# A change to a kernel

A Trainium2 kernel in raw Bass. Each change is traced through the code before it is run; then its result is given, and at the end why.

## The inputs

From the reference program:

~~~python
kernel_name = 'mk_xattn_seq_d2_seqx_r2_98df86'
~~~

The reference program's inputs, by name, type and shape:

~~~text
x: float32 [16, 256, 512]
ctx_1024: float32 [16, 256, 512]
mask_BxSxS2_bk0: bool [16, 256, 256]
L0_xattn_qn_w: float32 [512]
L0_xattn_qn_b: float32 [512]
L0_xattn_cn_w: float32 [512]
L0_xattn_cn_b: float32 [512]
L0_xattn_n2_w: float32 [512]
L0_xattn_n2_b: float32 [512]
L0_xattn_q_w: float32 [512, 512]
L0_xattn_kv_w: float32 [512, 1024]
L0_xattn_proj_w: float32 [512, 512]
L0_xattn_proj_b: float32 [512]
L0_xattn_fc1_w: float32 [512, 2048]
L0_xattn_fc1_b: float32 [2048]
L0_xattn_fc2_w: float32 [2048, 512]
L0_xattn_fc2_b: float32 [512]
L1_xattn_Wq1: float32 [16, 512, 32]
L1_xattn_Wk1: float32 [16, 512, 32]
L1_xattn_Wv1: float32 [16, 512, 32]
L1_xattn_Wq2: float32 [16, 512, 32]
L1_xattn_Wk2: float32 [16, 512, 32]
L1_xattn_Wv2: float32 [16, 512, 32]
L1_xattn_ln1_g: float32 [512]
L1_xattn_ln1_b: float32 [512]
L1_xattn_ln2_g: float32 [512]
L1_xattn_ln2_b: float32 [512]
L1_xattn_ln3_g: float32 [512]
L1_xattn_ln3_b: float32 [512]
L1_xattn_fc1_w: float32 [512, 512]
L1_xattn_fc1_b: float32 [512]
L1_xattn_fc2_w: float32 [512, 512]
L1_xattn_fc2_b: float32 [512]
~~~

## The kernel

This version passes the check below. Parts that the changes do not touch are left out, as marked.

~~~python
import math
from contextlib import ExitStack
import numpy as np
import concourse.bass as bass
from concourse import mybir
F32 = mybir.dt.float32
F32R = mybir.dt.float32r
BF16 = mybir.dt.bfloat16
I32 = mybir.dt.int32
U8 = mybir.dt.uint8
ALU = mybir.AluOpType
ACT = mybir.ActivationFunctionType
AX_X = mybir.AxisListType.X
P = 128
B, S, C = 16, 256, 512
# ... lines 16 to 18 left out
HC = P // DH
# ... lines 20 to 98 left out
OPENING, OPENED, ROOM = "opening", "opened", "room"
# ... lines 100 to 114 left out
def attention_phase(nc, kind, x_src, ctx_src, mask_src, dst, mats, vecs, common, last):
# ... lines 116 to 118 left out
    NP = 4 if two else 2
# ... lines 120 to 286 left out
    def sync(sp):
        def load_rows(b, first=False):
            if not first:
# ... lines 290 to 292 left out
                else:
                    hold(sp, s["t_ps"], NP * b, s)
# ... lines 295 to 304 left out
        def rows_by_quads(b):
            if not isinstance(b, int) or b > 2:
                hold(sp, s["t_ps"], NP * (b - 1) + 2, s)
# ... lines 308 to 313 left out
        def rows_to_see(b):
            hold(sp, s["x_seen"], b, s)
            if isinstance(b, int) and b <= 2:
                sp.wait_ge(s["t_ps"], NP * b)
# ... lines 318 to 325 left out
        def context_to_mask(b):
            hold(sp, s["t_ps"], NP * b, s)
            sp.dma_start(c_in[:], tokens(ctx_src, b)).then_inc(s["c_loaded"], IT)
        def normed_by_quads(b):
# ... lines 330 to 332 left out
            hold(sp, s["t_ps"], NP * b, s)
# ... lines 334 to 367 left out
        if causal:
            sp.wait_ge(last["t_lo"], KC * MLP_TURNS)
# ... lines 370 to 402 left out
        def turn(b, prev=True, nxt=True, after=True, late=True):
            ending = cross and not nxt
            if ending and b == B - 1:
                sp.wait_ge(s["t_ps"], NP * B)
# ... lines 407 to 429 left out
            elif after:
# ... lines 431 to 439 left out
        yield from turn(0, prev=False, late=False)
        yield from turn(1, late=False)
# ... lines 442 to 448 left out
        yield from turn(B, nxt=False, after=False)
# ... lines 450 to 455 left out
    def gpsimd(pool):
# ... lines 457 to 493 left out
        def gain(b, k):
            hold(pool, s["t_ps"], NP * b + k + 1, s)
# ... lines 496 to 501 left out
        def turned_hi(b, k):
            if k % 2 == 0 and not (isinstance(b, int) and b == 0):
                pool.wait_ge(*((s["qk_ps"], KC * b) if k else (s["x_left"], b)))
            hold(pool, s["t_act"], NP * b + k + 1, s)
# ... lines 506 to 545 left out
        def last_norm(b):
# ... lines 547 to 550 left out
            for t in range(TT):
                ins = pool.tensor_scalar(y[:, t], (y if cross else res)[:, t], minus_mean[i][:, t:t + 1],
                                         rstd[i][:, t:t + 1], ALU.add, ALU.mult)
                ins.then_inc(s["normed"], 1)
            pool.wait_ge(s["normed"], TT * b)
# ... lines 556 to 566 left out
        def turn(b, prev=True, cur=True, nxt=True):
            if masked_ctx:
                if nxt:
                    normalise(b + 1)
                elif cur:
# ... lines 572 to 574 left out
                if nxt and not prev:
                    for k in range(NP):
                        gain(b + 1, k)
                        turned_hi(b + 1, k)
                elif nxt:
# ... lines 580 to 638 left out
        if masked_ctx:
# ... lines 640 to 650 left out
            for k in range(NP):
# ... lines 652 to 672 left out
        yield from turn(0, prev=False)
# ... lines 674 to 681 left out
        yield from turn(B, cur=False, nxt=False)
# ... lines 683 to 685 left out
    def scalar(act):
# ... lines 687 to 691 left out
        def turned(b, k):
            act.wait_ge(s["t_ps"], NP * b + k + 1)
            if masked_ctx:
                at = 2 * (k // 2)
                for i in range(2):
                    ch = 2 * (k % 2) + i
                    ins = act.activation(t32[k // 2][:, k % 2, i, :], turned_rows(b, k)[:, i], ACT.Identity,
                                         scale=wcol[:, at, ch:ch + 1], bias=wcol[:, at + 1, ch:ch + 1])
                ins.then_inc(s["t_act"], 1)
                return
            if causal and k == 1 and (not isinstance(b, int) or b > 0):
                act.wait_ge(s["v_ps"], 2 * b)
            to = (xT if k < 2 else cT)[0][:, 2 * (k % 2):2 * (k % 2) + 2, :]
            act.activation(to, turned_rows(b, k), ACT.Copy).then_inc(s["t_hi"], 1)
        def qk(b, c):
# ... lines 707 to 710 left out
            elif cross:
# ... lines 712 to 765 left out
        def relu(b, p):
            act.wait_ge(s["f1_ps"], 2 * (b - 1) + p + 1)
            act.wait_ge(s["bias_done"], 1)
# ... lines 769 to 842 left out
        def causal_turn(b, prev, cur, nxt):
# ... lines 844 to 856 left out
            elif prev:
# ... lines 858 to 937 left out
            elif cur:
# ... lines 939 to 1105 left out
    def vector(dve):
# ... lines 1107 to 1115 left out
        def turn_over(b, k):
            if masked_ctx:
                if k % 2 == 0:
                    dve.wait_ge(s[f"quads_loaded{k // 2}"], LOADS * b)
                dve.wait_ge(s["t_lo"], NP * (b - 1) + k + 1)
                dve.transpose(turned_rows(b, k).rearrange("p c (a j) -> p c a j", j=QUAD),
                              quads[k // 2][:].rearrange("p a (i c) -> p c a i", c=KC)[:, 2 * (k % 2):2 * (k % 2) + 2]
                              ).then_inc(s["t_ps"], 1)
                return
            if cross:
                if k % 2 == 0:
                    sem, loads = (s["c_quads_loaded"], QUADS) if k else (s["x_quads_loaded"], TT * QUADS)
                    dve.wait_ge(sem, IT * loads * (b - 1))
                if isinstance(b, int) and b == 2:
                    dve.wait_ge(s["w_lo_done"], KC * 4)
                dve.wait_ge(s["t_lo"], NP * (b - 1) + k + 1)
                chans = slice(2 * (k % 2), 2 * (k % 2) + 2)
                if k < 2:
                    for t in range(TT):
                        ins = dve.transpose(t32[k][:, :, t * P:(t + 1) * P].rearrange("p c (a j) -> p c a j", j=QUAD),
                                            x_quads[t][:].rearrange("p a (i c) -> p c a i", c=KC)[:, chans])
                else:
                    ins = dve.transpose(t32[k][:].rearrange("p c (a j) -> p c a j", j=QUAD),
                                        c_in[:].rearrange("p t (a i c) -> p c (t a) i", a=4, c=KC)[:, chans])
                ins.then_inc(s["t_ps"], 1)
                return
            if k == 0:
                dve.wait_ge(s["x_loaded"], LOADS * (b + 1))
            if isinstance(b, int) and b == 0:
                dve.wait_ge(last["t_act"], KC * MLP_TURNS)
            elif not isinstance(b, int) or b > 1:
                dve.wait_ge(s["t_lo"], NP * (b - 1) + k + 1)
            dve.transpose(turned_rows(b, k).rearrange("p c (a j) -> p c a j", j=QUAD),
                          x_in[:].rearrange("p t (a i c) -> p c (t a) i", a=4, c=KC)[:, 2 * k:2 * k + 2]
                          ).then_inc(s["t_ps"], 1)
        def front(b):
# ... lines 1152 to 1167 left out
            elif masked_ctx:
# ... lines 1169 to 1185 left out
        def turned(b, k):
            dst_t = (xT if k < 2 else cT)
            sl = slice(2 * (k % 2), 2 * (k % 2) + 2)
            if masked_ctx:
                dve.wait_ge(s["t_hi"], NP * b + k + 1)
                dve.tensor_tensor(dst_t[1][:, sl, :], t32[k // 2][:, k % 2], dst_t[0][:, sl, :].bitcast(F32),
                                  ALU.subtract).then_inc(s["t_lo"], 1)
                return
            dve.wait_ge(s["t_hi"], NP * b + k + 1)
            dve.tensor_tensor(dst_t[1][:, sl, :], turned_rows(b, k), dst_t[0][:, sl, :].bitcast(F32), ALU.subtract
                              ).then_inc(s["t_lo"], 1)
        def qk_lo(b, c):
            r = c % 2
            G = QK_BANK
            dve.wait_ge(s["qk_hi"], KC * b + c + 1)
            dve.tensor_tensor(QK[:, r, 0:4:3, :], G[:].rearrange("p (a s) -> p a s", a=2),
                              QK[:, r, 1:3, :].bitcast(F32), ALU.subtract).then_inc(s["qk_lo"], 1)
# ... lines 1203 to 1219 left out
        def minima(b, c, heads=range(HC)):
            for h in heads:
                masks_and_minima(b, HC * c + h)
# ... lines 1223 to 1244 left out
        def normed(b, p):
            dve.wait_ge(s["z_ps"], 2 * b + p + 1)
            at = 2 * (p % 2)
            dve.tensor_tensor(z32[:, at:at + 2, :], OT[:].rearrange("p (c s) -> p c s", c=2),
                              O[:].rearrange("p (c s) -> p c s", c=2), ALU.mult).then_inc(s["z_done"], 2)
# ... lines 1250 to 1277 left out
        def shift_parts():
            dve.wait_ge(s["vec_loaded"], IT * NV)
            dve.wait_ge(s["stage_loaded3"], IT)
            chain.done(dve.tensor_scalar(shift[:], raw[3][:, 0], gb_col[:, 1, 0:1], None, ALU.mult))
            for k in range(1, KC):
                chain.wait()
                ins = dve.scalar_tensor_tensor(out=shift[:], in0=raw[3][:, k], scalar=gb_col[:, 1, k:k + 1],
                                               in1=shift[:], op0=ALU.mult, op1=ALU.add)
                if k < KC - 1:
                    chain.done(ins)
            ins.then_inc(s["shift_ready"], 1)
        def shift_through():
            dve.wait_ge(s["bias_ps"], 1)
            dve.tensor_tensor(f1c[:], W1[:, 0:KC], f1b[:], ALU.add).then_inc(s["bias_done"], 1)
# ... lines 1292 to 1325 left out
            sl = slice(2 * p, 2 * p + 2)
            dve.wait_ge(s["f1_act"], 2 * (b - 1) + p + 1)
            dve.tensor_copy(hT[0][:, sl, :], h32[:, sl, :]).then_inc(s["f1_hi"], 1)
            dve.wait_ge(s["f1_hi"], 2 * (b - 1) + p + 1)
            dve.tensor_tensor(hT[1][:, sl, :], h32[:, sl, :], hT[0][:, sl, :].bitcast(F32), ALU.subtract
                              ).then_inc(s["f1_lo"], 1)
        def fed(b, t):
            if t == 0:
                dve.wait_ge(stored, IT * (b - 1) + 1)
                dve.wait_ge(s["res_shifted"], b)
            dve.wait_ge(s["proj_ps"], TT * (b - 1) + t + 1)
            dve.tensor_tensor(y[:, t], W0[:], f2b[:], ALU.add).then_inc(s["proj_read"], 1)
            dve.wait_ge(s["proj_read"], TT * (b - 1) + t + 2)
            chain.done(dve.scalar_tensor_tensor(out=y[:, t], in0=y[:, t], scalar=m0[:, t:t + 1],
                                                in1=res[:, t], op0=ALU.mult, op1=ALU.add))
            chain.wait()
            chain.done(dve.bn_stats(stats[:, t, :], y[:, t]))
            if t == TT - 1:
                chain.hold(s)
                dve.sem_inc(s["res_free"], 1)
        def rows_kept(b):
            chain.done(dve.tensor_copy(m_cur[:], m_next[:]))
            if causal:
                chain.done(dve.tensor_copy(keep[:, bass.ds(b * TT, TT)], m_next[:]))
            chain.hold(s)
        def mask_turn(b, prev, cur, nxt, after=True):
            if cur and prev:
                minima(b, 0)
            if prev:
                post_lo(b, 0)
            if cur and prev:
                qk_lo(b, 1)
            if cur and not nxt:
                yield ROOM
            if prev:
                normed(b, -1)
                post_lo(b, 1)
            if not cur:
                yield ROOM
                yield ROOM
                project(b, 0)
                project(b, 1)
                return
            minima(b, 1)
            if nxt and prev:
                turn_over(b + 1, 0)
            qk_lo(b, 2)
            if nxt and prev:
                turn_over(b + 1, 1)
                turn_over(b + 1, 2)
            if not nxt:
                yield ROOM
# ... lines 1378 to 1405 stand in the diff
                project(b, 1)
            minima(b, 3)
            if not nxt:
                yield ROOM
                project(b, 1)
            if nxt and not prev:
                turned(b + 1, 2)
                turned(b + 1, 3)
            over_sums(b, 1)
            if not prev:
                matrix_lo(3)
            if nxt:
                qk_lo(b + 1, 0)
                mask_floats(b + 1)
            else:
                yield ROOM
                yield ROOM
            if nxt and after:
                front(b + 2)
            elif nxt:
                yield ROOM
                dve.sem_inc(s["chain"], 2)
                chain.k += 2
        def causal_turn(b, prev, cur, nxt):
            first = not prev
            if cur:
                minima(b, 0)
                cuts(b, 1)
                if first:
                    dve.tensor_reduce(common.largest[:, (MLP_TURNS - 1) * MLP_NT:], common.mlp_rows[:], AX_X,
                                      ALU.max, apply_absolute_value=True).then_inc(s["last_seen"], 1)
                    dve.wait_ge(s["last_seen"], 1)
            else:
                yield ROOM
            if nxt:
                turn_over(b + 1, 0)
            elif not cur:
                yield ROOM
            if cur and prev:
                attended(b, -2, 2)
            elif prev:
                attended(b, -1)
            if cur:
                rows_kept(b)
                qk_lo(b, 2)
            if nxt and prev:
                turn_over(b + 1, 1)
            if cur and not nxt:
                yield ROOM
            if not nxt:
                yield ROOM
            if not cur:
# ... lines 1458 to 1462 left out
            minima(b, 1)
            if first:
                turn_over(b + 1, 1)
# ... lines 1466 to 1482 left out
            minima(b, 2)
# ... lines 1484 to 1488 left out
            if not nxt:
                yield ROOM
            if prev:
                row_stats()
                ln_var(b, 0)
            attended(b, 0, 2)
            if first:
                yield ROOM
                yield ROOM
            if nxt:
                qk_lo(b + 1, 0)
            else:
                yield ROOM
            if first:
                yield ROOM
            minima(b, 3)
            if nxt:
                rows_seen(b + 1)
                cuts(b + 1, 0)
            else:
                yield ROOM
                attended(b, 2)
            if first:
                for _ in range(4):
                    yield ROOM
            if nxt:
                qk_lo(b + 1, 1)
            else:
                yield ROOM
        def cross_turn(b, prev, cur, nxt, after):
            if cur and prev:
                minima(b, 0)
            if nxt and prev:
                front(b + 1)
            if cur and prev:
                cuts(b, 1)
                qk_lo(b, 2)
            if prev:
                attended(b, -2, 2)
            if cur and prev:
                rows_kept(b)
            if nxt and prev:
                rows_seen(b + 1)
            if prev:
                add_z(b)
            if cur and prev:
                minima(b, 1)
            if prev:
                row_stats()
                ln_var(b, 0)
            if cur and prev:
                cuts(b, 2)
            if prev:
# ... lines 1542 to 1556 stand in the diff
                turned(b + 1, 1)
            if prev:
                chain.done(dve.tensor_copy(m0[:], keep[:, bass.ds((b - 1) * TT, TT)]))
                chain.wait()
            if nxt and not prev:
                turned(b + 1, 2)
# ... lines 1563 to 1570 stand in the diff
                hidden_parts(b, 0)
            if nxt and prev:
                turn_over(b + 1, 3)
            if nxt and prev:
                turned(b + 1, 2)
                turned(b + 1, 3)
            if cur:
                attended(b, 0, 2)
            if cur and prev:
# ... lines 1580 to 1592 stand in the diff
                qk_lo(b + 1, 1)
                matrix_lo(4, (2, 3))
            if nxt and after:
                turn_over(b + 2, 0)
                turn_over(b + 2, 1)
            if nxt and prev:
                qk_lo(b + 1, 0)
            if not nxt:
                last_rows(0, 2)
            if prev:
                fed(b, 0)
            if cur and not nxt:
                attended(b, 2)
            if nxt:
                if prev:
                    cuts(b + 1, 0)
            else:
                last_rows(2, KC - 1)
                last_sums()
            if prev:
                fed(b, 1)
            if nxt and prev:
                qk_lo(b + 1, 1)
            if prev:
                ln_var(b, 1)
        def last_sums():
            dve.wait_ge(s["exp_done"], UNITS * B)
            own = rs[:, :, HC:]
            chain.done(dve.reciprocal(own, sums[:, 1, :, HC:]))
            chain.wait()
            chain.done(dve.tensor_tensor(own, own, m_cur[:].unsqueeze(2).to_broadcast([P, TT, HC]), ALU.mult))
            chain.wait()
        def last_rows(c0, c1):
            dve.wait_ge(s["last_loaded"], IT)
            dve.wait_ge(s["z_done"], KC * (B - 1) + c1 + 1)
            for t in range(TT):
                ins = dve.tensor_tensor(x_in[:, t, c0 * P:c1 * P], x_in[:, t, c0 * P:c1 * P], z[:, t, c0 * P:c1 * P],
                                        ALU.add)
            chain.done(ins)
            chain.wait()
            for t in range(TT):
                for c in range(c0, c1):
                    ins = dve.bn_stats(last_stats[:, t, c, :], x_in[:, t, c * P:(c + 1) * P])
            chain.done(ins)
            chain.wait()
        def cross_end(b):
            chain.done(dve.tensor_copy(m0[:], keep[:, (B - 1) * TT:B * TT]))
            dve.wait_ge(s["z_ps"], KC * B)
            dve.tensor_tensor(z[:, :, C - P:C].rearrange("p t (h d) -> p t h d", h=HC),
                              O[:, S:].rearrange("p (t h d) -> p t h d", t=TT, h=HC),
                              rs[:, :, HC:].unsqueeze(3).to_broadcast([P, TT, HC, DH]), ALU.mult
                              ).then_inc(s["z_done"], 1)
# ... lines 1645 to 1680 left out
            dve.wait_ge(s["normed"], TT * (b - 1))
# ... lines 1682 to 1698 left out
        def turn(b, prev=True, cur=True, nxt=True, after=True):
# ... lines 1700 to 1703 left out
            elif cross:
# ... lines 1705 to 1709 left out
        if masked_ctx:
# ... lines 1711 to 1726 left out
            minima(0, 0)
# ... lines 1728 to 1730 left out
        if causal:
            dve.wait_ge(last["y_seen"], 1)
            rows_seen(0)
            turn_over(0, 0)
            turn_over(0, 1)
            yield OPENING
            matrix_lo(0)
            yield OPENING
            turned(0, 0)
            turned(0, 1)
            yield OPENING
            matrix_lo(1)
            yield OPENING
            matrix_lo(2)
            yield OPENING
            qk_lo(0, 0)
            cuts(0, 0)
            qk_lo(0, 1)
            yield OPENED
            dve.wait_ge(s["tri_done"], 2)
        if cross:
            for i in range(3):
                for k in range(KC):
                    matrix_lo(i, (k,))
                    yield OPENING
            front(0)
            yield OPENING
            rows_seen(0)
            yield OPENING
            turned(0, 0)
            yield OPENING
            turned(0, 1)
            yield OPENING
            turned(0, 2)
            yield OPENING
            turned(0, 3)
            yield OPENING
            qk_lo(0, 0)
            yield OPENING
            cuts(0, 0)
            yield OPENING
            qk_lo(0, 1)
            yield OPENING
            minima(0, 0)
            yield OPENING
            cuts(0, 1)
            qk_lo(0, 2)
            yield OPENING
            minima(0, 1)
            yield OPENING
            cuts(0, 2)
            qk_lo(0, 3)
# ... lines 1783 to 1788 stand in the diff
        yield from turn(0, prev=False)
        if causal:
            dve.sem_inc(common.s["past_mlp"], 1)
        if cross:
            dve.wait_ge(common.s["causal_stored"], IT * B + 1)
            dve.sem_inc(common.s["past_causal"], 1)
        with dve.Fori(1, B - 2 if two else B - 1) as b:
            yield from turn(b)
        if two:
            yield from turn(B - 2, after=False)
        yield from turn(B - 1, nxt=False)
        yield from turn(B, cur=False, nxt=False)
        if cross:
            dve.sem_inc(common.s["past_cross"], 1)
    def tensor(pe):
        def turn_over(b, k):
            src = x_in if k < 2 else c_in
            if k % 2 == 0:
                if masked_ctx and k == 0 and isinstance(b, int) and b == 0:
                    pe.wait_ge(s["first_ready"], TT)
                elif masked_ctx:
                    pe.wait_ge(s["x_ready"], 4 * b + k + 2)
                elif k == 0:
                    pe.wait_ge(s["x_loaded"], IT * (b + 1))
                else:
                    pe.wait_ge(s["c_masked"], TT * (b + 1))
            for i in range(2):
                ch = 2 * (k % 2) + i
                for t in range(TT):
                    tile = (src[:, t].rearrange("p (f k) -> p k f", k=KC)[:, ch] if spread(0)
                            else src[:, t, ch * P:(ch + 1) * P])
                    ins = pe.transpose(t_bank(b, k)[:, i * S + t * P:i * S + (t + 1) * P], tile, ident[:])
            ins.then_inc(s["t_ps"], 1)
        def values(b, t, part=None):
            ins = product(pe, V_BANK[:], lambda k, a: cT[a][:, k, t * P:(t + 1) * P],
                          lambda k, c: W[2][:, c, k, :], part)
            if part != 0:
                ins.then_inc(s["v_ps"], 1)
        def queries(b, c, half=None):
            return product(pe, QK_BANK[:, 0:S], lambda k, a: W[0][:, a, k, c * P:(c + 1) * P],
                           lambda k, p: xT[p][:, k, :], half)
        def keys(b, c, half=None):
            ins = product(pe, QK_BANK[:, S:2 * S], lambda k, a: W[1][:, a, k, c * P:(c + 1) * P],
                          lambda k, p: cT[p][:, k, :], half)
            if half != 0:
                ins.then_inc(s["qk_ps"], 1)
        def energies0(b, c):
            n = KC * b + c + 1
            pe.wait_ge(s["e0_in"], n)
            if c > 0:
                turned_free(b, c - 1)
            elif not isinstance(b, int) or b > 0:
                turned_free(b - 1, KC - 1)
            if c == 1 and isinstance(b, int) and b == 0:
                pe.wait_ge(s["len_ready"], 1)
            for n, (a, p) in enumerate(PASSES):
                ins = pe.matmul(PT[:, 0:S], Q0[:, a, :], QK[:, c % 2, 2 + p, :], start=(n == 0), stop=(n == 2))
            ins.then_inc(s["e0_ps"], 1)
        def scores(b, c):
            n = KC * b + c + 1
            r = c % 2
            pe.wait_ge(s["qk_lo"], n)
            if lengths:
                pe.wait_ge(s["cut_ready"], n)
            if c > 0 or not isinstance(b, int) or b > 0:
                pe.wait_ge(s["exp_done"], UNITS * b + HC * c)
                pe.wait_ge(s["copied"], UNITS * b + HC * c - 1)
            for qt in range(TT):
                at = slice(FROM[qt], FROM[qt] + WIDTH[qt])
                for m, (a, p) in enumerate(PASSES):
                    for h in range(HC):
                        own = slice(h * DH, (h + 1) * DH)
                        ins = pe.matmul(SC[h][:, at], QK[own, r, 1 - a, qt * P:(qt + 1) * P],
                                        QK[own, r, 2 + p, 0:WIDTH[qt]], start=(m == 0),
                                        stop=(masked_ctx and m == 2))
                if lengths:
                    for h in range(HC):
                        own = slice(h * DH, (h + 1) * DH)
                        ins = pe.matmul(SC[h][:, at], ones[own, :], cut[own, r, 0:WIDTH[qt]],
                                        start=False, stop=True)
            ins.then_inc(s["s_ready"], 1)
        def turn_probs(b, u):
            n = UNITS * b + u + 1
            h = u % HC
            pe.wait_ge(s["exp_done"], n)
            if h == (2 if u >= 0 and shared(b) else 3):
                probs_free(b, u // HC)
            if h == 3 and (cross and u < 0 or shared(b)):
                pe.wait_ge(s["copied"], n - 1)
            at = 0
            for kt in range(TT):
                for qt in range(TT):
                    if kt * P < WIDTH[qt]:
                        ins = pe.transpose(probs_bank(b, u)[:, at:at + P], prob[:, u % 4, qt, kt * P:(kt + 1) * P],
                                           ident[:])
                        at += P
            ins.then_inc(s["pt_ready"], 1)
# ... lines 1886 to 1977 left out
        def shift_through():
            pe.wait_ge(s["shift_ready"], 1)
            for m in range(KC):
                ins = pe.matmul(W1[:, m:m + 1], shift[:, m * P:(m + 1) * P], ones[:, 0:1].bitcast(F32),
                                start=True, stop=True)
            ins.then_inc(s["bias_ps"], 1)
        def first_product(out, i, lhs, rhs, t_lo):
            for k in range(KC):
                pe.wait_ge(s["w_lo_done"], KC * i + k + 1)
                if k % 2 == 0:
                    pe.wait_ge(s["t_lo"], t_lo + k // 2 + 1)
# ... lines 1989 to 2004 left out
        def mask_turn(b, prev, cur, nxt):
            if prev:
                scores(b, 0)
                attend(b, -2, 2)
                pe.wait_ge(s["qk_lo"], KC * b + 1)
                queries(b, 1)
# ... lines 2011 to 2019 left out
            scores(b, 1)
            pe.wait_ge(s["qk_lo"], KC * b + 2)
            queries(b, 2)
# ... lines 2023 to 2040 left out
            scores(b, 2)
            attend(b, 0, 2)
            pe.wait_ge(s["qk_lo"], KC * b + 3)
            queries(b, 3).then_inc(s["x_left"], 1)
# ... lines 2045 to 2060 left out
            scores(b, 3)
            if not nxt:
                project(b, 1, 1)
            if nxt and prev:
                pe.wait_ge(s["qk_lo"], KC * (b + 1))
                pe.wait_ge(s["t_lo"], NP * (b + 1) + 2)
                queries(b + 1, 0)
                pe.wait_ge(s["t_lo"], NP * (b + 2))
                keys(b + 1, 0)
            elif nxt:
                pe.wait_ge(s["qk_lo"], KC * (b + 1))
                pe.wait_ge(s["t_lo"], NP * (b + 1) + 2)
                queries(b + 1, 0)
            turn_probs(b, 12)
            turn_probs(b, 13)
            if nxt and not prev:
                pe.wait_ge(s["t_lo"], NP * (b + 2))
# ... lines 2078 to 2090 left out
        def causal_turn(b, prev, cur, nxt):
            if prev:
                turn_probs(b, -1)
            if cur:
                scores(b, 0)
# ... lines 2096 to 2106 left out
            queries(b, 2)
            if not prev:
                energies0(b, 1)
                keys(b, 2, 0)
            turn_probs(b, 0)
            if prev:
                energies0(b, 1)
# ... lines 2114 to 2122 left out
            scores(b, 1)
# ... lines 2124 to 2126 left out
            queries(b, 3)
            if nxt:
                keys(b, 3, 0)
            energies0(b, 2)
# ... lines 2131 to 2142 left out
            scores(b, 2)
            attend(b, 0, 2)
            if nxt:
                pe.wait_ge(s["t_lo"], NP * (b + 1) + 1)
                pe.wait_ge(s["qk_lo"], KC * (b + 1))
                queries(b + 1, 0, 0)
            energies0(b, 3)
            if nxt:
                pe.wait_ge(s["t_lo"], NP * (b + 2))
                queries(b + 1, 0, 1)
# ... lines 2153 to 2166 left out
            scores(b, 3)
            if not nxt:
                attend(b, 2)
            if nxt:
                pe.wait_ge(s["qk_lo"], KC * (b + 1) + 1)
                queries(b + 1, 1)
            else:
                yield ROOM
            if nxt:
                keys(b + 1, 1, 0)
                energies0(b + 1, 0)
# ... lines 2178 to 2189 left out
        def cross_turn(b, prev, cur, nxt):
            if prev:
                turn_probs(b, -1)
                scores(b, 0)
                attend(b, -2, 2)
                pe.wait_ge(s["qk_lo"], KC * b + 2)
                queries(b, 2)
                keys(b, 2)
                turn_probs(b, 0)
            if cur and prev:
                energies0(b, 1)
# ... lines 2201 to 2209 left out
            if cur:
                scores(b, 1)
                pe.wait_ge(s["qk_lo"], KC * b + 3)
                queries(b, 3)
                keys(b, 3)
                turn_probs(b, 4)
            if cur:
                energies0(b, 2)
                turn_probs(b, 5)
            if nxt and not prev:
                scores_taken(b, 6)
                turn_over(b + 1, 0)
                scores_taken(b, 7)
                turn_over(b + 1, 1)
            if cur and not prev:
                pe.wait_ge(s["v_ready"], 2 * b + 1)
                values(b, 1, 0)
                turn_probs(b, 6)
            elif cur:
                turn_probs(b, 6)
                pe.wait_ge(s["v_ready"], 2 * b + 1)
                values(b, 1, 0)
            if cur and not prev:
                values(b, 1, 1)
                turn_probs(b, 7)
                pe.wait_ge(s["t_lo"], NP * (b + 1) + 2)
                scores(b, 2)
                pe.wait_ge(s["v_ready"], 2 * b + 2)
                turn_over(b + 1, 2)
                pe.wait_ge(s["qk_lo"], KC * (b + 1))
                turn_over(b + 1, 3)
            elif cur:
                turn_probs(b, 7)
                scores(b, 2)
            if prev:
                pe.wait_ge(s["res_done"], b)
                if cur:
                    pe.wait_ge(s["qk_lo"], KC * (b + 1))
                else:
                    pe.wait_ge(s["f1_lo"], 2 * (b - 1))
                post_turn(b - 1, 0)
                pe.wait_ge(s["z_done"], KC * b + 1)
                post_turn(b - 1, 1)
            if cur:
                energies0(b, 3)
                if prev:
                    values(b, 1, 1)
            if prev:
                feed1(b, 0, (0,))
            if cur:
                if not prev:
                    pe.wait_ge(last["z_done"], KC * B + 1)
                attend(b, 0, 2)
                turn_probs(b, 8)
            if prev:
                feed1(b, 0, (1,))
            if cur:
                turn_probs(b, 9)
            if not prev:
                attended(b, 0, 2)
            if cur:
                turn_probs(b, 10)
            pe.wait_ge(s["v_ready"], 2 * b + 2)
            if prev:
# ... lines 2274 to 2285 stand in the diff
            if nxt:
                if prev:
# ... lines 2288 to 2294 stand in the diff
                keys(b + 1, 0)
            if cur:
                turn_probs(b, 12)
            if prev:
# ... lines 2299 to 2305 stand in the diff
                turn_probs(b, 13)
                if not nxt:
                    turn_probs(b, 14)
                    turn_probs(b, 15)
            if nxt:
                pe.wait_ge(s["qk_lo"], KC * (b + 1) + 1)
                queries(b + 1, 1)
                energies0(b + 1, 0)
            if prev:
                pe.wait_ge(s["proj_read"], TT * (b - 1) + 2)
                feed2(b, 1)
            if nxt and not prev:
                keys(b + 1, 1, 0)
            if nxt:
                turn_probs(b, 14)
# ... lines 2321 to 2326 stand in the diff
                cross_end(b)
            elif cross:
                cross_turn(b, prev, cur, nxt)
            elif masked_ctx and not cur:
                yield from mask_end(b)
            else:
                yield from (mask_turn if masked_ctx else causal_turn)(b, prev, cur, nxt)
        def first_queries():
            first_product(QK_BANK[:, 0:S], 0, lambda k, a: W[0][:, a, k, 0:P], lambda k, p: xT[p][:, k, :], 0)
        def first_keys():
            first_product(QK_BANK[:, S:2 * S], 1, lambda k, a: W[1][:, a, k, 0:P], lambda k, p: cT[p][:, k, :],
                          NP - 2).then_inc(s["qk_ps"], 1)
        def first_values():
            pe.wait_ge(s["w_lo_done"], 3 * KC)
            values(0, 0, 0)
            values(0, 0, 1)
        if masked_ctx:
            pe.wait_ge(s["pool_setup"], 1)
            pe.wait_ge(s["vec_loaded"], IT * NV)
            for k in range(KC):
                for q in range(QUADS):
                    ins = pe.matmul(PT[q * QUAD:(q + 1) * QUAD, 4 * k:4 * k + 4],
                                    ident[:].rearrange("p (i k) -> p k i", k=KC)[:, k], wraw[:, :, q],
                                    start=True, stop=True)
            ins.then_inc(s["columns_ps"], 1)
            turn_over(0, 0)
            turn_over(0, 1)
            pe.wait_ge(s["t_act"], 1)
            turn_over(0, 2)
            pe.wait_ge(s["t_act"], 2)
            turn_over(0, 3)
            first_queries()
            first_keys()
            pe.wait_ge(s["w_lo_done"], 2 * KC + 2)
            values(0, 0, 0)
            scores(0, 0)
            queries(0, 1)
            keys(0, 1)
            pe.wait_ge(s["w_lo_done"], 3 * KC)
            values(0, 0, 1)
            yield OPENED
        if causal:
            yield OPENING
            pe.wait_ge(last["gelu"], HID // P * MLP_TURNS)
            first_queries()
            first_keys()
            first_values()
            energies0(0, 0)
            pe.wait_ge(s["qk_lo"], 1)
            queries(0, 1)
            keys(0, 1)
            yield OPENED
        if cross:
            pe.wait_ge(last["v_ready"], 2 * B)
            turn_over(0, 0)
            yield OPENING
            pe.wait_ge(last["qk_lo"], KC * B)
            turn_over(0, 1)
            yield OPENING
            pe.wait_ge(s["t_lo"], 1)
            turn_over(0, 2)
            yield OPENING
            pe.wait_ge(s["t_lo"], 2)
            pe.wait_ge(s["w_lo_done"], KC)
            queries(0, 0)
            yield OPENING
            pe.wait_ge(s["t_lo"], 3)
            turn_over(0, 3)
            yield OPENING
            pe.wait_ge(s["t_lo"], 4)
# ... lines 2397 to 2400 left out
            queries(0, 1)
            yield OPENING
            pe.wait_ge(last["copied"], UNITS * (B - 1) + 12)
            energies0(0, 0)
# ... lines 2405 to 2411 left out
            scores(0, 0)
            yield OPENING
            pe.wait_ge(s["qk_lo"], 2)
            queries(0, 2)
# ... lines 2416 to 2419 left out
            energies0(0, 1)
# ... lines 2421 to 2438 left out
def mlp_phase(nc, x_src, dst, normed, w1, w2, n_w, n_b, b1, b2, common, last):
# ... lines 2440 to 2444 left out
    n_t = normed.rearrange("b s c -> (b s) c").rearrange("(n t p) c -> n p t c", t=NT, p=P)
    n_q = normed.rearrange("b s c -> (b s) c").rearrange("(n r) c -> n r c", r=N)
# ... lines 2447 to 2463 left out
    for n, bank in enumerate(banks(nc, "mlp", ("acc2", "acc3", "turned0", "turned1", "acc0", "acc1", "f1_0", "f1_1"))):
# ... lines 2465 to 2550 left out
    def scalar(act):
# ... lines 2552 to 2555 left out
        def turned(b, k):
            act.wait_ge(s["t_ps"], KC * b + k + 1)
            if k >= 2:
                act.wait_ge(s["t_lo"], KC * b + k - 1)
            act.activation(xT32[:, k % 2, :], TB[k % 2][:], ACT.Identity, scale=ncol[:, 0, k:k + 1],
                           bias=ncol[:, 1, k:k + 1]).then_inc(s["t_act"], 1)
# ... lines 2562 to 2614 left out
    def vector(dve):
# ... lines 2616 to 2627 left out
        def apply(b):
            dve.wait_ge(s["rstd_ready"], b + 1)
            if not isinstance(b, int) or b > 1:
                dve.wait_ge(s["xn_kept"], IT * (b - 1))
            elif b == 1:
                dve.wait_ge(s["t_ps"], KC)
            for t in range(NT):
                dve.tensor_scalar(xn[:, t], x[:, t], mv[:, t, 0:1], rstd[:, t:t + 1], ALU.subtract, ALU.mult
                                  ).then_inc(s["xn_ready"], 1)
        def matrix_lo(i, quarters=range(4)):
            dve.wait_ge(s["w_hi"], 4 * i + quarters[-1] + 1)
            for k in quarters:
                ins = dve.tensor_tensor(part_of(1, i)[:, k, :], stage[:, i % 2, k, :],
                                        part_of(0, i)[:, k, :].bitcast(F32), ALU.subtract)
            if k == 3:
                ins.then_inc(s["w_lo"], 1)
        def turned(b, k):
            dve.wait_ge(s["t_act"], KC * b + k + 1)
            dve.tensor_copy(xT[0][:, k, :], xT32[:, k % 2, :]).then_inc(s["t_hi"], 1)
            dve.wait_ge(s["t_hi"], KC * b + k + 1)
            dve.tensor_tensor(xT[1][:, k, :], xT32[:, k % 2, :], xT[0][:, k, :].bitcast(F32), ALU.subtract
                              ).then_inc(s["t_lo"], 1)
        def turn_over(b, k):
            if k == 0:
                dve.wait_ge(s["quads_loaded"], IT * QUADS * b)
            dve.wait_ge(s["t_act"], KC * b + k - 1 if k >= 2 else KC * b)
            dve.transpose(TB[k % 2][:].rearrange("p (a j) -> p a j", j=QUAD),
                          by_quad.rearrange("p a (i k) -> p k a i", k=KC)[:, k]).then_inc(s["t_ps"], 1)
        def split(b, m):
            r = m % 2
            dve.wait_ge(s["gelu"], MH * b + m + 1)
            dve.tensor_copy(hT[0][:, r, :], h32[:, r, :]).then_inc(s["h_hi"], 1)
            dve.wait_ge(s["h_hi"], MH * b + m + 1)
            dve.tensor_tensor(hT[1][:, r, :], h32[:, r, :], hT[0][:, r, :].bitcast(F32), ALU.subtract
                              ).then_inc(s["h_lo"], 1)
        def finish(b):
            dve.wait_ge(s["x_biased"], NT * (b + 1))
            for t in range(NT):
                dve.wait_ge(s["acc_ready"], NT * b + t + 1)
                ins = dve.tensor_tensor(y[:, t], ACC[t][:], y[:, t], ALU.add)
                ins.then_inc(s["acc_read"], 1)
            dve.wait_ge(s["acc_read"], NT * (b + 1) + 1)
            dve.sem_inc(s["out_ready"], 1)
        def rows_seen(b):
            dve.tensor_reduce(common.largest[:, bass.ds(b * NT, NT)], y[:], AX_X, ALU.max, apply_absolute_value=True
                              ).then_inc(s["y_seen"], 1)
        norm(0)
        yield OPENING
        apply(0)
        yield OPENING
        dve.wait_ge(last["v_ps"], 2 * B)
        matrix_lo(0, (0,))
        yield OPENING
        matrix_lo(0, (1,))
        yield OPENING
# ... lines 2683 to 2688 stand in the diff
        yield OPENING
        turned(0, 3)
        yield OPENING
        matrix_lo(1, (0, 1, 2))
        yield OPENING
        matrix_lo(1, (3,))
        yield OPENING
        split(0, 0)
        yield OPENED
        def turn(b, first=False):
            for m in range(MH):
                if not first or m > 0:
                    split(b, m)
                if first and 0 < m < 7:
                    matrix_lo(m + 1)
                if m == 2 and not first:
                    rows_seen(b - 1)
                if m == 8:
                    norm(b + 1)
                if m == 10:
                    apply(b + 1)
                if m == MH - 2:
                    if first:
                        dve.wait_ge(last["proj_read"], TT * B + 1)
                    for k in range(KC):
                        turn_over(b + 1, k)
            for k in range(KC):
                turned(b + 1, k)
            finish(b)
        turn(0, first=True)
        dve.sem_inc(common.s["past_mask"], 1)
        with dve.Fori(1, TURNS - 1) as b:
            turn(b)
        for m in range(MH):
            split(TURNS - 1, m)
            if m == 2:
                rows_seen(TURNS - 2)
            if m in (3, 6, 9, 11, 14):
                yield ROOM
        finish(TURNS - 1)
    def tensor(pe):
        def turn_over(k):
            if k == 0:
                pe.wait_ge(s["xn_ready"], NT)
            if k >= 2:
                pe.wait_ge(s["t_act"], k - 1)
            for t in range(NT):
                ins = pe.transpose(TB[k % 2][:, t * P:(t + 1) * P],
                                   xn[:, t].rearrange("p (f k) -> p k f", k=KC)[:, k], ident[:])
            ins.then_inc(s["t_ps"], 1)
        def hidden(b, m, first=False):
            if first and m % 4 == 0:
                pe.wait_ge(s["w_lo"], m // 2 + 1)
            for k in range(KC):
                if m == 0:
                    pe.wait_ge(s["t_lo"], KC * b + k + 1)
# ... lines 2745 to 2748 left out
        def down(b, m, first=False):
# ... lines 2750 to 2752 left out
            for t in range(NT):
                if first and m == 0:
                    if t == 0:
                        pe.wait_ge(last["copied"], HC * KC * B)
                    elif t == 1:
# ... lines 2758 to 2765 left out
                elif t == NT - 1:
# ... lines 2767 to 2779 left out
        turn_over(0)
        turn_over(1)
# ... lines 2782 to 2784 left out
        turn_over(2)
        turn_over(3)
# ... lines 2787 to 2795 left out
        yield from turn(0, first=True)
# ... lines 2797 to 2801 left out
def two_layers(nc, a, out):
# ... lines 2803 to 2811 left out
    normed = nc.dram_tensor("normed_rows", [B, S, C], F32).ap()
    phases.append(mlp_phase(nc, x1, x2, normed, a["L0_xattn_fc1_w"], a["L0_xattn_fc2_w"], a["L0_xattn_n2_w"],
# ... lines 2814 to 2874 left out
~~~

## The check

Each version is built for the chip and then run in the instruction-level simulator with its race detector on. The run must end, and the outputs must be finite and agree with the reference within bounds. A version can fail by a data race, a semaphore race, a deadlock, NaN or inf, wrong values, a read of memory that it has not written, or a refusal by the build. The simulator fills memory that was never written with NaN and refuses most reads of bytes that still belong to an earlier tile.

## Change 1, to the kernel above

~~~diff
--- before.py
+++ after.py
@@ -1378,28 +1378,26 @@
                 yield ROOM
             if prev:
                 project(b, 0)
-            minima(b, 2, (0, 1))
-            if not prev:
-                turn_over(b + 1, 0)
-            minima(b, 2, (2, 3))
+            minima(b, 2)
             if nxt and prev:
                 turn_over(b + 1, 3)
             over_sums(b, 0)
             if not prev:
+                turn_over(b + 1, 0)
                 turn_over(b + 1, 1)
+            if not nxt:
+                yield ROOM
             qk_lo(b, 3)
             if not prev:
                 turn_over(b + 1, 2)
-            if prev:
-                normed(b, 0)
+            normed(b, 0)
             if nxt and prev:
                 for k in range(NP):
                     turned(b + 1, k)
             elif nxt:
+                turn_over(b + 1, 3)
                 turned(b + 1, 0)
                 turned(b + 1, 1)
-                turn_over(b + 1, 3)
-                normed(b, 0)
             else:
                 yield ROOM
             if nxt and prev:
@@ -1542,15 +1540,12 @@
                 normed_rows(b)
             if cur and prev:
                 qk_lo(b, 3)
-            if nxt and not prev:
-                turned(b + 1, 0)
-                turned(b + 1, 1)
-            if cur:
+            if cur and prev:
                 minima(b, 2, (0, 1))
             if prev:
                 post_lo(b, 0)
                 post_lo(b, 1)
-            if cur:
+            if cur and prev:
                 minima(b, 2, (2, 3))
             if nxt and prev:
                 turned(b + 1, 0)
@@ -1563,8 +1558,6 @@
                 turned(b + 1, 3)
             if cur:
                 cuts(b, 3)
-            if not prev:
-                shift_parts()
             if nxt and prev:
                 turn_over(b + 1, 2)
             if prev:
@@ -1580,13 +1573,13 @@
                 minima(b, 3, (0, 1))
             if prev:
                 hidden_parts(b, 1)
-            else:
-                shift_through()
             if cur:
                 minima(b, 3, (2, 3) if prev else range(HC))
             if nxt and not prev:
+                shift_parts()
                 matrix_lo(3, (0, 1))
                 qk_lo(b + 1, 0)
+                shift_through()
                 matrix_lo(3, (2, 3))
                 cuts(b + 1, 0)
                 matrix_lo(4, (0, 1))
@@ -1783,6 +1776,9 @@
             front(1)
             rows_kept(0)
             rows_seen(1)
+            turned(1, 0)
+            turned(1, 1)
+            minima(0, 2)
             yield OPENED
         if not cross:
             dve.wait_ge(s["vec_loaded"], IT * NV)
@@ -2274,12 +2270,12 @@
                 feed1(b, 1, (0,))
                 attended(b, 0, 2)
                 feed1(b, 1, (1,))
-            if cur:
+            if cur and not prev:
+                scores(b, 3)
+                turn_probs(b, 11)
+            elif cur:
                 turn_probs(b, 11)
                 scores(b, 3)
-            if not prev:
-                pe.wait_ge(s["t_lo"], NP * (b + 2))
-                shift_through()
             if cur:
                 if not nxt:
                     attend(b, 2)
@@ -2288,7 +2284,7 @@
                     pe.wait_ge(s["f1_act"], 2 * (b - 1) + 1)
                     pe.wait_ge(s["t_lo"], NP * (b + 1) + 2)
                 else:
-                    pe.wait_ge(s["bias_done"], 1)
+                    pe.wait_ge(s["t_lo"], NP * (b + 2))
                 queries(b + 1, 0)
                 if prev:
                     pe.wait_ge(s["t_lo"], NP * (b + 2))
@@ -2299,7 +2295,7 @@
                 pe.wait_ge(s["f1_lo"], 2 * b)
                 feed2(b, 0)
             else:
-                pe.wait_ge(s["bias_done"], 1)
+                shift_through()
             if cur:
                 if not nxt:
                     attended(b, 2)
@@ -2321,6 +2317,7 @@
             if nxt and prev:
                 keys(b + 1, 1)
             elif nxt:
+                pe.wait_ge(s["bias_done"], 1)
                 keys(b + 1, 1, 1)
         def turn(b, prev, cur, nxt):
             if cross and not cur:
@@ -2683,6 +2680,7 @@
         dve.wait_ge(last["qk_ps"], KC * B)
         turned(0, 0)
         turned(0, 1)
+        yield OPENING
         matrix_lo(0, (2, 3))
         yield OPENING
         turned(0, 2)
~~~

### Trace

1. The hunks in the diff's order.
 - DVE `mask_turn`, first turn: `minima(b, 2)` is no longer split. `turn_over(b + 1, 0)` moves after `over_sums`, and `turn_over(b + 1, 3)` moves before `turned`. `normed(b, 0)` moves before the `turned` pair. One ROOM is added when `not nxt`.
 - DVE `cross_turn`: `turned(1, 0)`, `turned(1, 1)` and `minima(0, 2)` leave turn 0.
 - DVE `cross_turn`: `shift_parts` leaves its place after `cuts(b, 3)`.
 - DVE `cross_turn`: `shift_parts` now follows `minima(0, 3)`, and `shift_through` follows `qk_lo(b + 1, 0)`.
 - DVE cross opening: it gains the three calls that left turn 0.
 - PE `cross_turn`: `scores(0, 3)` comes before `turn_probs(0, 11)`. `shift_through` and its `t_lo` wait go.
 - PE: the wait before `queries(1, 0)` becomes `t_lo` instead of `bias_done`.
 - PE: `shift_through` now stands in the slot after `turn_probs(0, 12)`.
 - PE: the `bias_done` wait stands just before `keys(1, 1, 1)`.
 - MLP vector opening: one more OPENING.

2. Mask turn 0 on DVE. `turn_over(1, k)` waits `t_lo` >= 4*0+k+1, at most 4, and batch 0 has already given that. `normed(0, 0)` waits `z_ps` >= 1. Could that need something DVE issues later? PE prints `scores(b, 2)`, `attend(b, 0, 2)`, then `queries(b, 3)`, then `scores(b, 3)`. `scores(0, 2)` needs `qk_lo` 3 and `exp_done` 8, both served by earlier DVE work. Lines 2045 to 2060 come after the attend, so they cannot hold the attend back; the line that raises `z_ps` is left out. No cycle shows there. `turn_over(1, 3)` before `turned(1, 0)` keeps its `t_lo` 4 wait. The lines that give `turned_rows` are left out, and the waits printed in `turn_over` and `turned` are unchanged.

3. Rooms. The last mask turn gains one ROOM before `qk_lo(b, 3)`. The MLP opening gains one OPENING after `turned(0, 1)`. The counts move together. The driver is left out, so nothing more is drawn from it.

4. Cross opening on DVE. `turned(1, 0)` waits `t_hi` >= 4+1 = 5, which comes from PE `turn_over(1, 0)` in PE turn 0. Does an opening that waits on PE's turn 0 close a cycle? The opening already holds `minima(0, 1)` and `qk_lo(0, 3)`, whose inputs `scores(0, 1)` and `keys(0, 3)` are in PE turn 0. PE's next stop, `t_lo` >= 6 before `scores(0, 2)`, is met by `turned(1, 1)`, which stands before `minima(0, 2)`. That order is sound. Whether ACT's tail of the causal phase holds it back lies in omitted lines.

5. `scores(0, 3)` before `turn_probs(0, 11)`. `scores(0, 3)` waits `qk_lo` 4, `cut_ready` 4, `exp_done` 12 and `copied` 11. `copied` 11 needs `turn_probs` up to unit 10, which is issued earlier. `cuts(0, 3)` stands before `minima(0, 3)` on DVE. In the other order the same `copied` 11 leaves unit 11's bank uncopied, so that bank is not a score bank. The swap therefore overwrites no scores, and it closes on `pe.wait_ge(s["copied"], UNITS * b + HC * c - 1)`.

6. Deadlock check for the shift. On DVE: `minima(0, 3)`, `shift_parts` (`shift_ready` 1), `qk_lo(1, 0)` (needs `keys(1, 0)`), then `shift_through` (needs `bias_ps` 1). On PE: `queries(1, 0)`, `keys(1, 0)`, `turn_probs(0, 12)`, `shift_through`, `turn_probs(0, 13)`, wait `qk_lo` 5, `queries(1, 1)`, `energies0(1, 0)`, `keys(1, 1, 0)`, `turn_probs(0, 14)`, wait `bias_done`, `keys(1, 1, 1)`. `turn_probs(0, 12)` needs `exp_done` 13, fed by `minima(0, 3)`. No cycle appears.

7. Which PSUM bank is W1? Its definition is left out, so the printed waits have to show it.
 - In turn 0, `turn_over(1, 3)` waits `qk_lo` KC*1 = 4. That is the release of `QK_BANK`, so that bank holds turned rows until `t_lo` 8.
 - In later turns, `feed1(b, 0)` comes after `qk_lo` KC*(b+1), and `queries(b + 1, 0)` waits `f1_act` 2(b-1)+1. So hidden part 0 sits in `QK_BANK`.
 - `feed1(b, 1)` follows the wait on `v_ready` 2b+2, so part 1 sits in `V_BANK`.
 - `feed2` writes W0 after `f1_lo` 2b, and `feed2(b, 1)` directly follows `queries(b + 1, 1)` and its energies. W0 therefore cannot be `QK_BANK` and fits `V_BANK`.
 - Both `feed2` halves share W0, with a `proj_read` wait between them, as if the partner bank were busy. W1 then fits `QK_BANK`.
 - The removed code agrees. It waits `t_lo` 8 (bank free), writes W1 in `shift_through`, and waits `bias_done` before `queries(b + 1, 0)` refills `QK_BANK`. Those two waits bracket a stay in exactly that bank.

8. The new order under that mapping, with b = 0. `keys(1, 0)` completes `QK_BANK` and raises `qk_ps` to 5. ACT rounds it (`qk_hi` 5), and DVE reads it in `QK[:, r, 0:4:3, :], G[:]...` of `qk_lo(1, 0)`. PE goes on to `turn_probs(0, 12)` and then `pe.matmul(W1[:, m:m + 1], ..., start=True, stop=True)`, behind only `shift_ready` 1. DVE raises `shift_ready` before it issues `qk_lo(1, 0)`. Is the read ordered before the write by anything else? `exp_done` 13 concerns unit 12, not chunk 0 of batch 1. The wait on `qk_lo` 5 stands after `shift_through`. Nothing printed orders them: PE writes columns 0 to 3 while `qk_lo(1, 0)` may be reading the same bytes.

9. The other side of the same bank. PE then issues `queries(1, 1)` after `qk_lo` 5, which DVE raises before its `shift_through`. That DVE instruction reads `W1[:, 0:KC]`, and `queries(1, 1)` writes `QK_BANK[:, 0:S]`, columns 0 to 255. The guard on `bias_done` stands after `queries(1, 1)` and after `keys(1, 1, 0)`, too late for either. The Trainium skill's PSUM page says that a TensorE write and a VectorE read in one bank and quadrant at once are a collision, even at disjoint columns, and that the hardware does not arbitrate.

10. Could W1 be `V_BANK` instead? The late `bias_done` wait would then suffice before the next values. But W0 already fits that bank, and the two banks of the feed would have to coincide. The bracket of step 7 would also guard nothing. This stays open, because the definition is among the omitted lines.

11. Weighing. The mask, opening and score reorders close on their waits. The shift move drops the only guard between W1 and the query bank. The first unordered pair is PE `shift_through` against the read in `qk_lo(1, 0)`, followed by `queries(1, 1)` against the read of W1. The race detector would report these before any wrong bias reaches an output. The forecast is a data race on a PSUM bank, with the inferred bank mapping as the doubt.

Verdict before the run: it fails with a data race (chance of passing: 36 in 100).

### Result

The version failed with a data race.

~~~text
PsumBankConflict: PSUM bank conflict (core 0): PE WRITE(cross_work1) and the earlier Activation READ(cross_work1) both use PSUM bank 6, partitions 0-31, and nothing orders them: the earlier instruction is Activation instruction #2174 and engine PE is only synchronized with Activation instructions through #2169.
Prior Instruction I-6065 : ACT Activation wait:S[cross_s_ready]>=3 out=[dt.float32r@cross_qk_parts_168_set+256:[[2048, 128], [1, 512]]] in=[dt.float32@cross_work1_set:[[512, 128], [1, 512]], 0, 1, 0] func=ActivationFunctionType.Copy  update:S[cross_qk_hi]++1
Current Instruction I-9389 :  PE Matmult wait:S[cross_shift_ready]>=1 out=[dt.float32@cross_work1_set:[[512, 128], [1, 1]]] in=[dt.float32@all_ones_54_set:[[128, 128], [1, 1]], dt.float32@cross_raw2_206_set:[[2048, 128], [1, 128]]] start_tensor_calc=True stop_tensor_calc=True tile_size=(128, 128) tile_position=(0, 0) 
~~~

## Trying a fix

Step 8 found this pair. `cross_work1` in bank 6 is both W1 and `QK_BANK`: Activation #2174, raising `cross_qk_hi`, reads it, and PE knows Activation only through #2169. Step 9's `queries(1, 1)` needs mending too. W1's stay must run from `qk_lo` 5 to `bias_done` 1.

~~~diff
--- before.py
+++ after.py
@@ -2295,6 +2295,4 @@
                 pe.wait_ge(s["f1_lo"], 2 * b)
                 feed2(b, 0)
-            else:
-                shift_through()
             if cur:
                 if not nxt:
@@ -2306,4 +2304,7 @@
             if nxt:
                 pe.wait_ge(s["qk_lo"], KC * (b + 1) + 1)
+                if not prev:
+                    shift_through()
+                    pe.wait_ge(s["bias_done"], 1)
                 queries(b + 1, 1)
                 energies0(b + 1, 0)
@@ -2318,5 +2319,4 @@
                 keys(b + 1, 1)
             elif nxt:
-                pe.wait_ge(s["bias_done"], 1)
                 keys(b + 1, 1, 1)
         def turn(b, prev, cur, nxt):
~~~

The existing wait for `qk_lo` 5 now puts both reads of the chunk before the W1 write, and `bias_done` 1 puts DVE's read before `queries(1, 1)`. DVE issues `qk_lo(1, 0)` directly before its `shift_through`, and PE needs only `exp_done` 14 for unit 13 on the way, so no cycle shows. Semaphore counts stay. The doubt is a later fault in omitted lines, such as the reuse of the staging buffer that holds `shift`. Chance of passing: 83 in 100.

The patched version passed the check.

The run confirms that the shift product may follow `qk_lo` 5 and precede `queries(1, 1)`; the patched version was not run on a chip. It cures the fault. Given up is the late `bias_done` wait. `energies0(1, 0)`, which writes `PT`, could perhaps stand before that wait.

"Step 8 found this pair" is false: step 8 paired PE's write with DVE's read. "W1's stay must run from `qk_lo` 5" is too strong: before the change it preceded `queries(1, 0)`.

## Why change 1 failed

The message and the Trainium skill's PSUM page give the rule: two engines on one bank and quadrant need an order. Before the change, the product ran between `t_lo` 8 and `bias_done` 1, ahead of `queries(1, 0)`.

By that page the fault would also be real on a chip (not run): columns 0 to 3 of the queries can also be overwritten before they are read.

The trace in hindsight. Steps 7 and 8 decided it: the bank was inferred from the waits, then the missing order was found.

Step 11 is false in "The first unordered pair is PE `shift_through` against the read in `qk_lo(1, 0)`": the message names the earlier Activation read of the same bank, which step 8 mentioned only in passing ("ACT rounds it"). Its "drops the only guard between W1 and the query bank" is loose too: step 7 had named two waits, and both still stand in the failing version, but they no longer bracket `shift_through` alone: `queries(1, 0)` and `keys(1, 0)` now stand between them too.

The doubt of step 10 is settled: `QK_BANK` and `W1` are the same bank. The second fault, of step 9, was not reported. The patched version lacks it, since `bias_done` is waited for before `queries(1, 1)`.

Steps 2, 3 and 4 rested partly on left-out lines, and steps 5 and 7 on inferred banks. The patched version passed with those reorders in place.

To carry over. When a short product that borrows a shared PSUM bank is moved, check that its waits cover every engine still reading the bank's previous contents, and that its own reader is waited for before the next write there. A semaphore for its input alone need not do either: here `shift_ready` did neither.
